# A change to a kernel

A Trainium2 kernel in raw Bass. Each change is traced through the code before it is run; then its result is given, and at the end why.

## The inputs

From the reference program:

~~~python
kernel_name = 'mk_recurrent_d2_jaxref_r8_7d2e1e'
~~~

The reference program's inputs, by name, type and shape:

~~~text
L0_attn_Z: float32 [8, 512, 128]
L0_attn_in_proj_w: float32 [512, 128]
L0_attn_conv_w: float32 [256, 4]
L0_attn_conv_b: float32 [256]
L0_attn_x_proj_w: float32 [40, 256]
L0_attn_dt_proj_w: float32 [256, 8]
L0_attn_dt_proj_b: float32 [256]
L0_attn_A_log: float32 [256, 16]
L0_attn_D: float32 [256]
L0_attn_out_proj_w: float32 [128, 256]
L0_attn_mlp_w1: float32 [512, 128]
L0_attn_mlp_b1: float32 [512]
L0_attn_mlp_w2: float32 [128, 512]
L0_attn_mlp_b2: float32 [128]
L0_attn_norm1_w: float32 [128]
L0_ffn_Wg: float32 [128, 24]
L0_ffn_W1: float32 [24, 128, 512]
L0_ffn_b1: float32 [24, 512]
L0_ffn_W2: float32 [24, 512, 128]
L0_ffn_b2: float32 [24, 128]
L0_ffn_ln_hid_w: float32 [4, 512]
L0_ffn_ln_hid_b: float32 [4, 512]
L0_ffn_ln_out_w: float32 [128]
L0_ffn_ln_out_b: float32 [128]
L1_attn_gamma: float32 [128]
L1_attn_w_qkv: float32 [3072, 128]
L1_attn_w_out: float32 [128, 1024]
L1_ffn_wg: float32 [128, 128]
L1_ffn_we: float32 [128, 128, 128]
~~~

## The kernel

This version passes the check below. Parts that the changes do not touch are left out, as marked.

~~~python
from contextlib import ExitStack
import numpy as np
import concourse.bass as bass
from concourse import mybir
F32 = mybir.dt.float32
BF16 = mybir.dt.bfloat16
U32 = mybir.dt.uint32
ALU = mybir.AluOpType
ACT = mybir.ActivationFunctionType
AX_X = mybir.AxisListType.X
P = 128
B, L, D = 8, 512, 128
# ... lines 13 to 15 left out
DI, DS, DTR, KC = 256, 16, 8, 4
# ... lines 17 to 25 left out
        self.eng, self.sem, self.n = eng, sem, 0
# ... lines 27 to 38 left out
    def sem(self, name):
        return self.ctx.enter_context(self.nc.semaphore(f"{self.tag}_{name}"))
# ... lines 41 to 55 left out
def layernorm_stage(nc, src_dram, xn_dram, x_rows, xn_rows, xnT, ident, tag, loads):
    G = 4
    steps = NT // G
    with ExitStack() as ctx:
# ... lines 60 to 91 left out
        def _(dve):
# ... lines 93 to 95 left out
            for g in range(steps + 1):
                if g < steps:
# ... lines 98 to 106 left out
                    v.tensor_scalar(rstd[:, t], mv[:, t, 1], 1e-5, None, ALU.add).then_inc(var_ready, 1)
# ... lines 108 to 125 left out
        def _(act):
            for g in range(steps + 2):
# ... lines 128 to 131 left out
                if 1 <= g <= steps:
                    act.wait_ge(scale_ready, g)
                    for n in range((g - 1) * G, g * G):
                        ins = nc.scalar.activation(xn_rows[:, n, :], x_rows[:, n, :], ACT.Identity,
                                                   scale=rstd[:, n:n + 1], bias=nm[:, n:n + 1])
                    ins.then_inc(normed, 1)
                if g >= 2:
                    act.wait_ge(turned, g - 1)
                    nc.scalar.activation(xnT[:, g - 2, KC - 1:PAD], pt[:, (g - 2) % 4, :],
                                         ACT.Copy).then_inc(evacuated, 1)
def mamba_input_stage(nc, w, xnT, xT, z, beside):
    with ExitStack() as ctx:
# ... lines 144 to 147 left out
        folded = s.sem("folded")
        product = s.sem("product")
        activated = s.sem("activated")
        block = ctx.enter_context(nc.Block())
        @block.vector
        def _(dve):
            for k in range(KC):
                nc.vector.tensor_tensor(taps[:, k, :], w["in_T"][:, 0:DI], w["conv_rows"][:, k, :],
                                        ALU.mult).then_inc(folded, 1)
            for _ in beside.vector(dve):
                pass
        def tensor_steps(pe):
            yield
            pe.wait_ge(folded, KC)
            for n in range(B * 4):
                b, e = divmod(n, 4)
                if n >= 3:
                    pe.wait_ge(activated, n - 2)
                if e < HALF:
                    for k in range(KC):
                        last = nc.tensor.matmul(pj[:, n % 3, :], taps[:, k, e * P:(e + 1) * P],
                                                xnT[:, b, k:k + L], start=(k == 0), stop=(k == KC - 1))
                else:
                    for k in range(2):
                        at = KC - 1 + (2 * (e - HALF) + k) * P
                        last = nc.tensor.matmul(pj[:, n % 3, k * DI:(k + 1) * DI], xnT[:, b, at:at + P],
                                                w["in_T"][:, DI:2 * DI], start=True, stop=True)
                last.then_inc(product, 1)
                yield
        def scalar_steps(act):
            yield
            for n in range(B * 4):
                b, e = divmod(n, 4)
                act.wait_ge(product, n + 1)
                if e < HALF:
                    nc.scalar.activation(xT[:, e, b * L:(b + 1) * L], pj[:, n % 3, :], ACT.Silu,
                                         bias=w["conv_b"][:, e:e + 1]).then_inc(activated, 1)
                else:
                    t = b * TB + 2 * (e - HALF)
                    nc.scalar.activation(z[:, t:t + 2, :].rearrange("p a b -> p (a b)"), pj[:, n % 3, :],
                                         ACT.Silu).then_inc(activated, 1)
                yield
        @block.tensor
        def _(pe):
            side_by_side(tensor_steps(pe), beside.tensor(pe))
        @block.scalar
        def _(act):
            side_by_side(scalar_steps(act), beside.scalar(act))
def side_by_side(main, beside):
    for _ in main:
        next(beside, None)
    for _ in beside:
        pass
PE_SLOTS, ACT_SLOTS, DVE_SLOTS = 4, 2, 2
def scan_stage(nc, w, xT, z, spare, beside):
    PAIRS = DS // 2
    STEPS = B * PAIRS
    RS = 4
    with ExitStack() as ctx:
        s = Scope(nc, ctx, "sc")
        negA = spare.sb("negA", [P, 2, DS])
        bc3 = s.sb("bc3", [96, 2, L], BF16)
        diagD = spare.sb("diagD", [P, HALF, P])
        dtr = s.sb("dtr", [DTR, L])
        dt = s.sb("dt", [P, 2, 2, L])
        u = s.sb("u", [P, 2, 2, L])
        lost = spare.sb("lost", [P, L])
        logs = s.sb("logs", [P, 2, L])
        rest = logs[0:96, 0, :]
        mid = logs[0:96, 1, :].bitcast(BF16)[:, 0:L]
        dA = s.sb("dA", [P, 4, 2, L])
        st = s.sb("st", [P, RS, 2, L])
        p_b = s.ps("p_b", [P, L])
        p_c = s.ps("p_c", [P, 2, L])
        p_y = s.ps("p_y", [P, TB, DI])
        p_x = s.ps("p_x", [P, L])
        chain = s.sem("chain")
        a_chain = s.sem("a_chain")
        exp_A = s.sem("exp_A")
        neg_A = s.sem("neg_A")
# ... lines 228 to 233 stand in the diff
        mag_read = s.sem("mag_read")
        ln_ready = s.sem("ln_ready")
        dt_done = s.sem("dt_done")
        u_ready = s.sem("u_ready")
        b_ready = s.sem("b_ready")
        b_used = s.sem("b_used")
        c_ready = s.sem("c_ready")
        hc_ready = s.sem("hc_ready")
        hc_used = s.sem("hc_used")
        decay_ready = s.sem("decay_ready")
        scanned = s.sem("scanned")
        diag_D = s.sem("diag_D")
        gated = s.sem("gated")
        y_turned = s.sem("y_turned")
        yT_ready = s.sem("yT_ready")
        block = ctx.enter_context(nc.Block())
        def scalar_steps(act):
            link = Chain(act, a_chain)
            def copy_dt_rank(b):
                act.wait_ge(xp_ready, b + 1)
# ... lines 254 to 259 stand in the diff
                act.wait_ge(bc_done, b + 1)
                if n:
                    act.wait_ge(u_ready, n)
                nc.scalar.activation(dt[:, b % 2, h, :], p_x[:, :], ACT.Relu, bias=w["dt_b"][:, h:h + 1])
# ... lines 264 to 269 stand in the diff
                nc.scalar.activation(xT[:, h, b * L:(b + 1) * L], p_x[:, :], ACT.Copy).then_inc(yT_ready, 1)
# ... lines 271 to 276 stand in the diff
            act.wait_ge(neg_A, 1)
            def decays(i, h):
                b, q = divmod(i, PAIRS)
                m = 2 * i + h
                if q == 0:
                    act.wait_ge(dt_done, 2 * b + h + 1)
                if m >= 4:
                    act.wait_ge(scanned, m - 3)
                for j in range(2):
                    ins = nc.scalar.activation(dA[:, m % 4, j, 1:L], dt[:, b % 2, h, 1:L], ACT.Exp,
                                               scale=negA[:, h, 2 * q + j:2 * q + j + 1])
                ins.then_inc(decay_ready, 1)
            decays(0, 0)
            decays(0, 1)
            copy_dt_rank(1)
            for i in range(STEPS):
# ... lines 293 to 298 stand in the diff
                yield
# ... lines 300 to 306 stand in the diff
                if b and q in (5, 6):
                    take_yT(b - 1, q - 5)
                if b + 2 < B and q == 7:
                    copy_dt_rank(b + 2)
            for h in range(HALF):
                take_yT(B - 1, h)
        def tensor_steps(pe):
            def x_project(b):
                if b:
                    pe.wait_ge(mag_read, 2 * b)
                if b >= 3:
                    pe.wait_ge(yT_ready, 2 * (b - 2))
                for h in range(HALF):
                    ins = nc.tensor.matmul(p_x[0:96 + DTR, :], w["xproj_T"][:, h, :], xT[:, h, b * L:(b + 1) * L],
                                           start=(h == 0), stop=(h == 1))
                ins.then_inc(xp_ready, 1)
            def dt_project(b, h):
                n = 2 * b + h
                pe.wait_ge(dr_copied, b + 1)
                if h == 0:
                    pe.wait_ge(bc_read, b + 1)
                else:
                    pe.wait_ge(mag_read, n)
                nc.tensor.matmul(p_x[:, :], w["dt_T"][:, h * P:(h + 1) * P], dtr[:, :],
                                 start=True, stop=True).then_inc(dt_product, 1)
            def broadcast_b(i, j):
                b, q = divmod(i, PAIRS)
                if q == 0 and j == 0:
                    pe.wait_ge(bc_done, b + 1)
                if i or j:
                    pe.wait_ge(b_used, 2 * i + j)
                n = 2 * q + j
                nc.tensor.matmul(p_b[:, :], w["sel"][:, n * P:(n + 1) * P], bc3[:, b % 2, :], start=True,
                                 stop=True).then_inc(b_ready, 1)
            def broadcast_c(i):
                b, q = divmod(i, PAIRS)
                if i:
                    pe.wait_ge(hc_ready, 2 * i)
                for j in range(2):
                    n = DS + 2 * q + j
                    ins = nc.tensor.matmul(p_c[:, j, :], w["sel"][:, n * P:(n + 1) * P], bc3[:, b % 2, :],
                                           start=True, stop=True)
                ins.then_inc(c_ready, 1)
            def start_y(b):
                if b:
                    pe.wait_ge(gated, b)
                else:
                    pe.wait_ge(diag_D, 1)
                for t in range(TB):
                    for h in range(HALF):
                        nc.tensor.matmul(p_y[:, t, h * P:(h + 1) * P], xT[:, h, b * L + t * P:b * L + (t + 1) * P],
                                         diagD[:, h, :], start=(t % 2 == 0 and h == 0), stop=False)
            def sum_states(i, h):
                b, q = divmod(i, PAIRS)
                if q == 0 and h == 0:
                    start_y(b)
                pe.wait_ge(hc_ready, 2 * i + h + 1)
                for j in range(2):
                    for t in range(TB):
                        ins = nc.tensor.matmul(p_y[:, t, h * P:(h + 1) * P],
                                               st[:, (2 * i + h) % RS, j, t * P:(t + 1) * P], w["ident"],
                                               is_transpose=True, start=False,
                                               stop=(q == PAIRS - 1 and h == 1 and j == 1 and t % 2 == 1))
                ins.then_inc(hc_used, 1)
            def turn_y(b, h):
                pe.wait_ge(gated, b + 1)
                if h:
                    pe.wait_ge(yT_ready, 2 * b + 1)
                else:
                    pe.wait_ge(mag_read, 2 * min(b + 3, B))
                    if b:
                        pe.wait_ge(yT_ready, 2 * b)
                for t in range(TB):
                    ins = nc.tensor.transpose(p_x[:, t * P:(t + 1) * P], z[:, b * TB + t, h * P:(h + 1) * P],
                                              w["ident"])
                ins.then_inc(y_turned, 1)
            x_project(0)
            dt_project(0, 0)
            dt_project(0, 1)
            x_project(1)
            broadcast_b(0, 0)
            for i in range(STEPS):
                b, q = divmod(i, PAIRS)
                broadcast_b(i, 1)
                if b + 1 < B:
                    if q == 1:
                        dt_project(b + 1, 0)
                    if q == 3:
                        dt_project(b + 1, 1)
                if b and q in (5, 6):
                    turn_y(b - 1, q - 5)
                if b + 2 < B and q == 7:
                    x_project(b + 2)
                yield
                if i + 1 < STEPS:
                    broadcast_b(i + 1, 0)
                if i:
                    sum_states(i - 1, 0)
                broadcast_c(i)
                yield
                if i:
                    sum_states(i - 1, 1)
                yield
                yield
                if i % 2:
                    yield
            sum_states(STEPS - 1, 0)
            sum_states(STEPS - 1, 1)
            for h in range(HALF):
                turn_y(B - 1, h)
        def vector_steps(dve):
            link = Chain(dve, chain)
            dve.wait_ge(exp_A, 1)
            nc.vector.tensor_scalar(negA[:, :, :], negA[:, :, :], -1.0, None, ALU.mult).then_inc(neg_A, 1)
            nc.vector.memset(dA[:, :, :, 0:1], 0.0).then_inc(cleared, 1)
# ... lines 422 to 445 stand in the diff
                                        ALU.mult).then_inc(u_ready, 1)
            def gate(b):
                dve.wait_ge(hc_used, 2 * PAIRS * (b + 1))
                t = slice(b * TB, (b + 1) * TB)
                nc.vector.tensor_tensor(z[:, t, :], p_y[:, :, :], z[:, t, :], ALU.mult).then_inc(gated, 1)
            def times_b(i, j):
                b, q = divmod(i, PAIRS)
                dve.wait_ge(b_ready, 2 * i + j + 1)
                if q == 0 and j == 0:
                    dve.wait_ge(u_ready, 2 * b + 2)
                m = 2 * i
                if m >= RS and j == 0:
                    dve.wait_ge(hc_used, m - RS + 2)
                nc.vector.tensor_tensor(st[:, m % RS:m % RS + 2, j, :], u[:, b % 2, :, :],
                                        p_b[:, :].unsqueeze(1).broadcast_to([P, HALF, L]),
                                        ALU.mult).then_inc(b_used, 1)
            def times_c(i, h):
                m = 2 * i + h
                dve.wait_ge(c_ready, i + 1)
# ... lines 465 to 471 stand in the diff
                b, q = divmod(i, PAIRS)
                times_b(i, 0)
                if i:
                    times_c(i - 1, 0)
                if q == 1 and b:
                    gate(b - 1)
                times_b(i, 1)
                if i:
                    times_c(i - 1, 1)
                yield
                dve.wait_ge(b_used, 2 * i + 2)
                for h in range(HALF):
                    m = 2 * i + h
                    dve.wait_ge(decay_ready, m + 1)
                    nc.vector.tensor_tensor_scan(st[:, m % RS, :, :].rearrange("p a b -> p (a b)"),
                                                 dA[:, m % 4, :, :].rearrange("p a b -> p (a b)"),
                                                 st[:, m % RS, :, :].rearrange("p a b -> p (a b)"),
# ... lines 489 to 495 stand in the diff
                if i % 4 == 3:
                    yield
            times_c(STEPS - 1, 0)
            times_c(STEPS - 1, 1)
            gate(B - 1)
        @block.scalar
        def _(act):
            side_by_side(scalar_steps(act), beside.scalar(act))
        @block.tensor
        def _(pe):
            side_by_side(tensor_steps(pe), beside.tensor(pe))
        @block.gpsimd
        def _(pool):
            for _ in beside.pool(pool):
                pass
        @block.vector
        def _(dve):
            side_by_side(vector_steps(dve), beside.vector(dve))
        @block.sync
        def _(sp):
            beside.sync(sp)
def mamba_output_stage(nc, w, yT, xn_rows, s_rows, beside):
    with ExitStack() as ctx:
        s = Scope(nc, ctx, "mo")
        z = s.sb("z", [P, NT, D])
        zT = s.sb("zT", [P, 2, L])
        hT = s.sb("hT", [P, 2, FC, L])
        sq = s.sb("sq", [P, TB, D])
        acc = s.sb("acc", [P, NT])
        eps = s.sb("eps", [P, 1])
        root = s.sb("root", [P, NT])
        p_o = s.ps("p_o", [P, L])
        p_t = s.ps("p_t", [P, 2, L])
        p_h = s.ps("p_h", [P, 3, L])
        p_m = s.ps("p_m", [P, L])
        chain = s.sem("chain")
        projected = s.sem("projected")
        o_used = s.sem("o_used")
        a_chain = s.sem("a_chain")
        eps_set = s.sem("eps_set")
        root_ready = s.sem("root_ready")
        z_ready = s.sem("z_ready")
        z_turned = s.sem("z_turned")
        zT_ready = s.sem("zT_ready")
        h_product = s.sem("h_product")
        h_ready = s.sem("h_ready")
        m_product = s.sem("m_product")
        m_used = s.sem("m_used")
        s_ready = s.sem("s_ready")
        beside.s_ready = s_ready
        block = ctx.enter_context(nc.Block())
        def tensor_steps(pe):
            pe.wait_ge(beside.weights_in, 16 * len(beside.weights))
            for b in range(B):
                if b:
                    pe.wait_ge(o_used, b)
                for j in range(TB):
                    for h in range(HALF):
                        ins = nc.tensor.matmul(p_o[:, j * D:(j + 1) * D], yT[:, h, b * L + j * P:b * L + (j + 1) * P],
                                               w["out_T"][:, h, :], start=(h == 0), stop=(h == 1))
                ins.then_inc(projected, 1)
                yield
            yield
            def hidden(b):
                pe.wait_ge(z_ready, b + 1)
                if b >= 2:
                    pe.wait_ge(zT_ready, b - 1)
                for j in range(TB):
                    ins = nc.tensor.transpose(p_t[:, b % 2, j * P:(j + 1) * P], z[:, b * TB + j, :], w["ident"])
                ins.then_inc(z_turned, 1)
                pe.wait_ge(zT_ready, b + 1)
                for f in range(FC):
                    n = FC * b + f
                    if n >= 3:
                        pe.wait_ge(h_ready, n - 2)
                    nc.tensor.matmul(p_h[:, n % 3, :], w["w1_T"][:, f * P:(f + 1) * P], zT[:, b % 2, :],
                                     start=True, stop=True).then_inc(h_product, 1)
            hidden(0)
            for b in range(B):
                if b + 1 < B:
# ... lines 576 to 585 left out
        def scalar_steps(act):
# ... lines 587 to 593 left out
            def roots(t):
                nc.scalar.activation(root[:, t], acc[:, t], ACT.Sqrt, scale=1.0 / D,
                                     bias=eps[:, 0:1]).then_inc(root_ready, 1)
# ... lines 597 to 602 left out
            for b in range(B):
# ... lines 604 to 606 left out
                nc.scalar.activation(zT[:, b % 2, :], p_t[:, b % 2, :], ACT.Copy).then_inc(zT_ready, 1)
                for f in range(FC):
# ... lines 609 to 612 left out
                    nc.scalar.activation(hT[:, b % 2, f, :], p_h[:, n % 3, :], ACT.Gelu,
                                         bias=w["b1"][:, f:f + 1]).then_inc(h_ready, 1)
# ... lines 615 to 622 left out
        def vector_steps(dve):
# ... lines 624 to 639 left out
            for b in range(B + 1):
                if b < B:
# ... lines 642 to 644 left out
                    nc.vector.tensor_tensor(z[:, t, :], rows(p_o), xn_rows[:, t, :], ALU.add).then_inc(o_used, 1)
# ... lines 646 to 651 left out
            for b in range(B):
                t = slice(b * TB, (b + 1) * TB)
                link(nc.vector.tensor_tensor(s_rows[:, t, :], z[:, t, :],
                                             w["b2"][:, :].unsqueeze(1).broadcast_to([P, TB, D]), ALU.add))
                dve.wait_ge(m_product, b + 1)
                nc.vector.tensor_tensor(s_rows[:, t, :], rows(p_m), s_rows[:, t, :], ALU.add).then_inc(m_used, 1)
# ... lines 658 to 689 left out
def routing_programs(nc, ctx, w, r, xnT, wg, cfg, tag, scratch):
# ... lines 691 to 715 left out
    S = scratch.sb("S", [P, NT])
# ... lines 717 to 788 left out
    def scalar(act):
        yield from [None] * gaps[3]
        act.wait_ge(shifted, 1)
        for t in range(NT):
            nc.scalar.activation(ex[:, t, :], lg[:, t, :], ACT.Exp, bias=nmx[:, t:t + 1],
# ... lines 794 to 796 left out
        if r.GT is not None:
            for b in range(B):
                act.wait_ge(g_turned, b + 1)
                nc.scalar.activation(gate_rows(r.GT, b * TB, TB), p_l[0:E, b % 2, :], ACT.Copy).then_inc(g_copied, 1)
    def vector(dve):
        link = Chain(dve, chain)
# ... lines 803 to 814 left out
        v.tensor_tensor(d21[:, :], mx[:, :, 1], mx[:, :, 0], ALU.subtract)
# ... lines 816 to 822 left out
        for i in range(steps):
            for k in range(2):
                ins = v.tensor_tensor(acc[k][:, i + 1, :], acc[k][:, i, :],
                                      m[k][:, i * groups:(i + 1) * groups, :].rearrange("p a b -> p (a b)"), ALU.add)
# ... lines 827 to 837 left out
        for k in range(2):
# ... lines 839 to 845 left out
            link(v.tensor_reduce(loc[:, k, :], ex[:, :, :], AX_X, ALU.add))
        link(v.tensor_scalar(valid[:, :, :], loc[:, :, :], float(C), None, ALU.is_lt))
        if split:
            link(v.scalar_tensor_tensor(out=lo[:, :, :], in0=lo_e[:, :, :], scalar=float(C), in1=loc[:, :, :],
                                        op0=ALU.mult, op1=ALU.add))
            link(v.tensor_tensor(lo[:, :, :], lo[:, :, :], valid[:, :, :], ALU.mult))
            link(v.tensor_scalar(rows[:, :, :], valid[:, :, :], -1000.0, 1000.0, ALU.mult, ALU.add))
            link(v.tensor_tensor(lo[:, :, :], lo[:, :, :], rows[:, :, :], ALU.add))
# ... lines 854 to 863 left out
        link(v.scalar_tensor_tensor(out=rows[:, :, :], in0=idx[:, :, :], scalar=float(row), in1=loc[:, :, :],
                                    op0=ALU.mult, op1=ALU.add))
        link(v.tensor_tensor(rows[:, :, :], rows[:, :, :], valid[:, :, :], ALU.mult))
        if groups > 1:
            for k in range(2):
                ins = v.tensor_tensor(rows[:, k, :].rearrange("p (a b) -> p a b", b=groups),
                                      rows[:, k, :].rearrange("p (a b) -> p a b", b=groups),
                                      w["group_base"][:, 0:groups].unsqueeze(1).broadcast_to([P, steps, groups]),
                                      ALU.add)
# ... lines 873 to 876 left out
        link(v.tensor_tensor(den[:, :], g[:, 0, :], g[:, 1, :], ALU.add))
# ... lines 878 to 886 left out
        link(v.tensor_tensor(tabf[:, :, :], tabf[:, :, :], pt[:, :, 1, :], ALU.add))
        link(v.tensor_copy(r.tab[:, :, :], tabf[:, :, :]))
        if r.GT is not None:
            link(v.tensor_tensor(ex[:, :, :], m[0][:, :, :], bcast(r.wk[:, 0, :], E), ALU.mult))
            link(v.tensor_tensor(lg[:, :, :], m[1][:, :, :], bcast(r.wk[:, 1, :], E), ALU.mult))
            v.tensor_tensor(ex[:, :, :], ex[:, :, :], lg[:, :, :], ALU.add).then_inc(g_ready, 1)
        yield
    return Programs(tensor, scalar, vector)
class Moe0Experts:
# ... lines 896 to 984 left out
    def pool(self, pool):
# ... lines 986 to 1005 left out
        def weigh(u):
# ... lines 1007 to 1012 left out
            nc.gpsimd.tensor_tensor(ro, ro, self.w["ln_b"][:, g, :], ALU.add).then_inc(self.weighted, 1)
# ... lines 1014 to 1116 left out
    def scalar(self, act):
        nc, bank, ro = self.nc, self.bank, self.ro
        def copy_turned(e):
            act.wait_ge(self.piece_made, 5 * e + 1)
            nc.scalar.activation(self.xgT[:, e % 2, :], bank[:, 5 * e % 2, 0:HG * CP], ACT.Copy).then_inc(
                self.piece_read, 1)
        copy_turned(0)
        for e in range(E0):
            if e >= 2:
                act.wait_ge(self.stored1[e % 2], 16 * (e // 2))
            for h in range(HG):
                k = 5 * e + 1 + h
                act.wait_ge(self.piece_made, k + 1)
                nc.scalar.activation(self.out1[:, e % 2, h, :], bank[0:CP, k % 2, :], ACT.Copy).then_inc(
# ... lines 1131 to 1136 left out
        def diagonals(t):
            if t < NT:
                if t >= 2:
                    act.wait_ge(self.biased, t - 1)
                for k in range(2):
                    ins = nc.scalar.activation(self.diag[:, t % 2, k, :], self.w["ident"], ACT.Copy,
# ... lines 1143 to 1148 left out
        for u in range(self.UNITS + 4):
# ... lines 1150 to 1154 left out
            if 2 <= u < self.UNITS + 2:
# ... lines 1156 to 1159 left out
                for t in range(2 * n, 2 * n + 2):
                    nc.scalar.activation(ro[:, t % 6, :], self.hb[:, t % 4, :], ACT.Identity,
                                         scale=self.rstd[:, t:t + 1], bias=self.nm[:, t:t + 1]).then_inc(
                                             self.centred, 1)
            yield
            if 1 <= u <= self.UNITS:
                act.wait_ge(self.var_ready, 2 * u)
                t = slice(2 * u - 2, 2 * u)
                nc.scalar.activation(self.rstd[:, t], self.mv[:, t, 1], ACT.Ln, bias=self.eps[:, 0:1]).then_inc(
# ... lines 1169 to 1171 left out
            if u < self.UNITS:
                for t in range(2 * u, 2 * u + 2):
# ... lines 1174 to 1177 left out
                    nc.scalar.activation(self.hb[:, t % 4, :], bank[:, t % 2, :], ACT.Copy).then_inc(
# ... lines 1179 to 1182 left out
        def copy_out(e):
# ... lines 1184 to 1186 left out
            nc.scalar.activation(self.out2[:, e % 2, :, :].rearrange("p a b -> p (a b)"), bank[0:CP, 1, :],
                                 ACT.Copy).then_inc(self.out2_ready, 1)
        for e in range(E0):
            for h in range(HG):
# ... lines 1191 to 1194 left out
                nc.scalar.activation(self.rT[:, n % 3, :], bank[:, 0, 0:FC * CP], ACT.Copy).then_inc(self.rT_ready, 1)
# ... lines 1196 to 1200 left out
    def vector(self, dve):
        nc, r, v = self.nc, self.r, self.nc.vector
        link = Chain(dve, self.chain)
        v.memset(self.eps[:, :], 1e-6).then_inc(self.eps_set, 1)
        yield from [None] * (DVE_SLOTS * (E0 + 1))
        for u in range(self.UNITS + 4):
# ... lines 1207 to 1212 left out
            if 1 <= u <= self.UNITS:
# ... lines 1214 to 1217 left out
                link(v.scalar_tensor_tensor(out=half, in0=self.mv[:, t, 1], scalar=1e-6, in1=half,
                                            op0=ALU.add, op1=ALU.mult))
                link(v.scalar_tensor_tensor(out=y, in0=half, scalar=1.5, in1=y, op0=ALU.add, op1=ALU.mult))
# ... lines 1221 to 1223 left out
class Moe0Output:
# ... lines 1225 to 1282 left out
    def weigh_on_pool(self, pool, q):
# ... lines 1284 to 1289 left out
        nc.gpsimd.tensor_tensor(o, o, w["ln_out_b"][:, :].unsqueeze(1).broadcast_to([P, 4, D]),
                                ALU.add).then_inc(self.weighted, 1)
# ... lines 1292 to 1302 left out
    def scalar(self, act):
# ... lines 1304 to 1308 left out
        def centre(t):
            nc.scalar.activation(self.o[:, t, :], self.o[:, t, :], ACT.Identity, scale=self.rstd[:, t:t + 1],
                                 bias=self.nm[:, t:t + 1]).then_inc(self.centred, 1)
# ... lines 1312 to 1327 left out
    def vector(self, dve):
        r, v, w = self.r, self.nc.vector, self.w
        link = Chain(dve, self.chain)
# ... lines 1331 to 1336 left out
        for u in range(2 * B):
            for t in range(2 * u, 2 * u + 2):
# ... lines 1339 to 1341 left out
                link(v.scalar_tensor_tensor(out=self.o[:, t, :], in0=self.yk[:, t % 4, 0, :],
                                            scalar=r.wk[:, 0, t:t + 1], in1=self.bank[:, j * D:(j + 1) * D],
                                            op0=ALU.mult, op1=ALU.add))
                v.scalar_tensor_tensor(out=self.o[:, t, :], in0=self.yk[:, t % 4, 1, :], scalar=r.wk[:, 1, t:t + 1],
                                       in1=self.o[:, t, :], op0=ALU.mult, op1=ALU.add).then_inc(self.combined, 1)
            pair = slice(2 * u, 2 * u + 2)
            dve.wait_ge(self.combined, 2 * u + 2)
            link(v.tensor_tensor(self.o[:, pair, :], self.o[:, pair, :], self.xn_rows[:, pair, :], ALU.add))
# ... lines 1350 to 1355 left out
            ins = v.tensor_scalar(self.nm[:, pair], self.mv[:, pair, 1], 1e-6, None, ALU.add)
# ... lines 1357 to 1365 left out
        for c in (2, 3):
# ... lines 1367 to 1370 left out
            v.tensor_tensor(o, o, w["ln_out_b"][:, :].unsqueeze(1).broadcast_to([P, 8, D]),
                            ALU.add).then_inc(self.weighted, 1)
        dve.wait_ge(self.x_in, 16)
        for c in range(4):
# ... lines 1375 to 1378 left out
            link(v.tensor_tensor(self.x_rows[:, t, :], self.x_rows[:, t, :], self.o[:, t, :], ALU.add))
# ... lines 1380 to 1384 left out
def attention_input_stage(nc, w, xn_dram, x_rows, xn_rows, xaT, M, N, loads):
    with ExitStack() as ctx:
# ... lines 1387 to 1438 left out
        def _(dve):
            link = Chain(dve, chain)
            v = nc.vector
            for g in range(B + 2):
                if g < B:
# ... lines 1444 to 1449 left out
                    v.tensor_scalar(rstd[:, tiles(g)], mv[:, tiles(g), 1], 1e-5, None, ALU.add).then_inc(var_ready, 1)
# ... lines 1451 to 1514 left out
        def _(act):
            act.wait_ge(consts_in, 16 * len(loads))
            for g in range(B + 5):
# ... lines 1518 to 1520 left out
                if 1 <= g <= B:
                    act.wait_ge(scale_ready, g)
                    for t in range((g - 1) * TB, g * TB):
                        ins = nc.scalar.activation(xn_rows[:, t, :], x_rows[:, t, :], ACT.Identity,
                                                   scale=rstd[:, t:t + 1], bias=nm[:, t:t + 1])
# ... lines 1526 to 1529 left out
                if 2 <= g <= B + 1:
# ... lines 1531 to 1534 left out
                    nc.scalar.activation(xnT[:, b % 2, :], p_n[:, b % 2, :], ACT.Copy).then_inc(evacuated, 1)
                if 3 <= g <= B + 2:
                    b = g - 3
                    act.wait_ge(a_turned, b + 1)
                    nc.scalar.activation(xaT[:, b, :], p_a[:, b % 2, :], ACT.Copy, scale=w["gamma"]).then_inc(
                        xaT_ready, 1)
                if 3 <= g <= 6:
# ... lines 1542 to 1544 left out
                    nc.scalar.activation(dst, p_w[:, n % 2, :], ACT.Copy,
                                         scale=SCALE if n < 2 else 1.0).then_inc(fold_copied, 1)
                if g >= 5:
# ... lines 1548 to 1551 left out
                    nc.scalar.activation(xn_rows[:, tiles(b), :].rearrange("p a d -> p (a d)"), p_l[:, b % 2, :],
                                         ACT.Copy).then_inc(lg_copied, 1)
def attention_stage(nc, w, xaT, M, N, s_rows, beside):
    NI = B * NH
    BANKS = [(3,), (2, 0), (1,)]
    with ExitStack() as ctx:
# ... lines 1558 to 1659 left out
        def scalar_steps(act):
            def copy_query(n):
# ... lines 1662 to 1664 left out
                nc.scalar.activation(qT[:, n % 3, :], p_q[:, :], ACT.Copy).then_inc(q_copied, 1)
            def copy_value(k):
# ... lines 1667 to 1671 left out
                nc.scalar.activation(V[:, b % 2, t, half * 512:(half + 1) * 512], value_bank(k),
                                     ACT.Copy).then_inc(v_copied, 1)
            def exps(n):
# ... lines 1675 to 1678 left out
                for k, tiles in enumerate(BANKS):
                    act.wait_ge(maxed, 3 * n + k + 1)
                    for i in tiles:
                        bank, c = SIM_AT[i]
                        K = (i + 1) * P
                        ins = nc.scalar.activation(pr[:, n % 2, bank, c:c + K], p_s[:, bank, c:c + K], ACT.Exp,
                                                   bias=nmx[:, n % 2, i:i + 1], accum_out=sums[:, n % 3, i:i + 1])
# ... lines 1686 to 1698 left out
        def vector_steps(dve):
# ... lines 1700 to 1709 left out
            def add_head(n):
# ... lines 1711 to 1713 left out
                for i in range(TB):
# ... lines 1715 to 1717 left out
                    else:
                        ins = v.scalar_tensor_tensor(out=o, in0=p_o[:, i, :], scalar=sums[:, n % 3, i:i + 1], in1=o,
                                                     op0=ALU.mult, op1=ALU.add)
# ... lines 1721 to 1752 left out
class Moe1:
# ... lines 1754 to 1783 left out
        self.S, self.d21, self.nmx, self.den = (s.sb(n, [P, NT]) for n in ("S", "d21", "nmx", "den"))
# ... lines 1785 to 1838 left out
    def pool(self, pool):
        nc, r, w = self.nc, self.r, self.w
        link = Chain(pool, self.p_chain)
        iota = w["iota"]
        for c in range(self.NC):
# ... lines 1844 to 1849 left out
            for i in range(c * TB, (c + 1) * TB):
                for k in range(2):
                    if i == 0:
                        ins = nc.gpsimd.tensor_copy(self.acc[k][:, 0, :], self.m[k][:, 0, :])
                    else:
                        ins = nc.gpsimd.tensor_tensor(self.acc[k][:, i, :], self.acc[k][:, i - 1, :],
                                                      self.m[k][:, i, :], ALU.add)
# ... lines 1857 to 1957 left out
    def scalar(self, act):
        nc = self.nc
        yield from [None] * self.EXP_STEP
        for t in range(NT):
            if t % TB == 0:
                act.wait_ge(self.shifted, t // TB + 1)
            nc.scalar.activation(self.lg[:, t, :], self.lg[:, t, :], ACT.Exp, bias=self.nmx[:, t:t + 1],
# ... lines 1965 to 1970 left out
        def copy_turned(q):
# ... lines 1972 to 1974 left out
            nc.scalar.activation(self.xgT[:, q % 2, :], self.bank[:, 0:2 * P], ACT.Copy).then_inc(self.xT_ready, 1)
        copy_turned(0)
        for q in range(self.NP):
# ... lines 1978 to 1980 left out
            nc.scalar.activation(self.out[:, q % 4, :, :].rearrange("p i d -> p (i d)"), self.bank[:, 2 * D:4 * D],
                                 ACT.Copy).then_inc(self.copied, 1)
# ... lines 1983 to 1991 left out
    def vector(self, dve):
        r, v = self.r, self.nc.vector
        link = Chain(dve, self.chain)
# ... lines 1995 to 2006 left out
        def split_index():
# ... lines 2008 to 2012 left out
            v.tensor_tensor(self.d21[:, :], mx[:, :, 1], mx[:, :, 0], ALU.subtract).then_inc(self.split, 1)
        def place(n):
# ... lines 2015 to 2020 left out
            link(v.tensor_reduce(self.loc[:, k, t], self.ex[:, :, :], AX_X, ALU.add))
# ... lines 2022 to 2034 left out
        def locate():
            valid, lo, loc = self.valid, self.lo, self.loc
            link(v.tensor_scalar(valid[:, :, :], loc[:, :, :], float(C1), None, ALU.is_lt))
            link(v.scalar_tensor_tensor(out=lo[:, :, :], in0=self.lo_e[:, :, :], scalar=float(C1), in1=loc[:, :, :],
                                        op0=ALU.mult, op1=ALU.add))
            link(v.tensor_tensor(lo[:, :, :], lo[:, :, :], valid[:, :, :], ALU.mult))
            link(v.tensor_scalar(rows[:, :, :], valid[:, :, :], -1000.0, 1000.0, ALU.mult, ALU.add))
            v.tensor_tensor(lo[:, :, :], lo[:, :, :], rows[:, :, :], ALU.add).then_inc(self.lo_ready, 1)
            dve.wait_ge(self.lo_ready, 1)
            link(v.scalar_tensor_tensor(out=rows[:, :, :], in0=self.idx[:, :, :], scalar=float(C1), in1=loc[:, :, :],
                                        op0=ALU.mult, op1=ALU.add))
            link(v.tensor_tensor(rows[:, :, :], rows[:, :, :], valid[:, :, :], ALU.mult))
            link(v.tensor_copy(r.back[:, :, :], rows[:, :, :]))
        def gates():
# ... lines 2049 to 2051 left out
            link(v.tensor_tensor(den[:, :], g[:, 0, :], g[:, 1, :], ALU.add))
# ... lines 2053 to 2058 left out
        def table():
            dve.wait_ge(self.tabled, self.NC)
            link(v.tensor_scalar(self.tabf[:, :], self.bank[:, 0:self.HI], float(NT), None, ALU.mult))
            link(v.tensor_tensor(self.tabf[:, :], self.tabf[:, :], self.bank[:, self.HI:2 * self.HI], ALU.add))
            v.tensor_copy(r.tab[:, 0, :], self.tabf[:, :]).then_inc(self.tab_ready, 1)
        def combine(u):
            for t in range(2 * u, 2 * u + 2):
# ... lines 2066 to 2068 left out
                v.scalar_tensor_tensor(out=o, in0=self.yk[:, t % 4, 1, :], scalar=r.wk[:, 1, t:t + 1], in1=o,
                                       op0=ALU.mult, op1=ALU.add).then_inc(self.combined, 1)
# ... lines 2071 to 2090 left out
        for b in range(B):
# ... lines 2092 to 2095 left out
            v.tensor_tensor(self.x_rows[:, t, :], self.x_rows[:, t, :], self.o[:, t, :], ALU.add).then_inc(
# ... lines 2097 to 2253 left out
~~~

## The check

Each version is built for the chip and then run in the instruction-level simulator with its race detector on. The run must end, and the outputs must be finite and agree with the reference within bounds. A version can fail by a data race, a semaphore race, a deadlock, NaN or inf, wrong values, a read of memory that it has not written, or a refusal by the build. The simulator fills memory that was never written with NaN and refuses most reads of bytes that still belong to an earlier tile.

## Change 1, to the kernel above

~~~diff
--- before.py
+++ after.py
@@ -228,6 +228,9 @@
         cleared = s.sem("cleared")
         xp_ready = s.sem("xp_ready")
         dr_copied = s.sem("dr_copied")
+        hi_copied = s.sem("hi_copied")
+        mid_copied = s.sem("mid_copied")
+        sum_ready = s.sem("sum_ready")
         bc_read = s.sem("bc_read")
         bc_done = s.sem("bc_done")
         dt_product = s.sem("dt_product")
@@ -254,6 +257,15 @@
                 if b:
                     act.wait_ge(dt_product, 2 * b)
                 nc.scalar.activation(dtr[:, :], p_x[96:96 + DTR, :], ACT.Copy).then_inc(dr_copied, 1)
+            def copy_hi(b):
+                act.wait_ge(xp_ready, b + 1)
+                if b >= 2:
+                    act.wait_ge(c_ready, PAIRS * (b - 1))
+                nc.scalar.activation(bc3[:, b % 2, :], p_x[0:96, :], ACT.Copy).then_inc(hi_copied, 1)
+            def copy_mid(b):
+                act.wait_ge(bc_read, b + 1)
+                nc.scalar.activation(mid, rest, ACT.Copy)
+                nc.scalar.activation(bc3[32:64, b % 2, :], rest[32:64, :], ACT.Copy).then_inc(mid_copied, 1)
             def softplus_logs(b, h):
                 n = 2 * b + h
                 act.wait_ge(dt_product, n + 1)
@@ -264,6 +276,7 @@
                 nc.scalar.activation(lost[:, :], p_x[:, :], ACT.Abs, bias=w["dt_b"][:, h:h + 1]).then_inc(mag_read, 1)
                 act.wait_ge(mag_read, n + 1)
                 link(nc.scalar.activation(logs[:, 0, :], lost[:, :], ACT.Exp, scale=-1.0))
+                nc.scalar.activation(lost[:, :], logs[:, 0, :], ACT.Identity, bias=1.0).then_inc(sum_ready, 1)
                 nc.scalar.activation(logs[:, 1, :], logs[:, 0, :], ACT.Ln, bias=1.0).then_inc(ln_ready, 1)
             def take_yT(b, h):
                 act.wait_ge(y_turned, 2 * b + h + 1)
@@ -271,6 +284,8 @@
             nc.scalar.preload_act_table_set("natural_log_exp_and_others")
             nc.scalar.activation(negA[:, :, :], w["A_log"][:, :, :], ACT.Exp).then_inc(exp_A, 1)
             copy_dt_rank(0)
+            copy_hi(0)
+            copy_mid(0)
             softplus_logs(0, 0)
             softplus_logs(0, 1)
             act.wait_ge(cleared, 1)
@@ -293,6 +308,10 @@
                 b, q = divmod(i, PAIRS)
                 if i + 1 < STEPS:
                     decays(i + 1, 0)
+                if b + 1 < B and q == 0:
+                    copy_hi(b + 1)
+                if b + 1 < B and q == 1:
+                    copy_mid(b + 1)
                 yield
                 if i + 1 < STEPS:
                     decays(i + 1, 1)
@@ -300,7 +319,7 @@
                 if i % 4 == 3:
                     yield
                 if b + 1 < B:
-                    if q == 1:
+                    if q == 2:
                         softplus_logs(b + 1, 0)
                     if q == 4:
                         softplus_logs(b + 1, 1)
@@ -422,24 +441,22 @@
             for h in range(HALF):
                 ins = nc.vector.tensor_scalar(diagD[:, h, :], w["ident"], w["D"][:, h:h + 1], None, ALU.mult)
             ins.then_inc(diag_D, 1)
-            def split_bc(b):
-                dve.wait_ge(dr_copied, b + 1)
-                hi = bc3[:, b % 2, :]
-                link(nc.vector.tensor_copy(hi, p_x[0:96, :]))
-                nc.vector.tensor_tensor(rest, p_x[0:96, :], hi, ALU.subtract).then_inc(bc_read, 1)
-                dve.wait_ge(bc_read, b + 1)
-                link(nc.vector.tensor_copy(mid, rest))
-                nc.vector.tensor_copy(bc3[32:64, b % 2, :], mid[32:64, :])
+            def split_rest(b):
+                dve.wait_ge(hi_copied, b + 1)
+                nc.vector.tensor_tensor(rest, p_x[0:96, :], bc3[:, b % 2, :], ALU.subtract).then_inc(bc_read, 1)
+            def split_low(b):
+                dve.wait_ge(mid_copied, b + 1)
                 nc.vector.tensor_tensor(bc3[64:96, b % 2, :], rest[64:96, :], mid[64:96, :],
                                         ALU.subtract).then_inc(bc_done, 1)
                 dve.wait_ge(bc_done, b + 1)
             def softplus(b, h):
                 n = 2 * b + h
                 em = logs[:, 0, :]
+                dve.wait_ge(sum_ready, n + 1)
+                link(nc.vector.scalar_tensor_tensor(out=lost[:, :], in0=lost[:, :], scalar=-1.0, in1=em,
+                                                    op0=ALU.add, op1=ALU.subtract))
                 dve.wait_ge(ln_ready, n + 1)
-                link(nc.vector.tensor_scalar(lost[:, :], em, 1.0, 1.0, ALU.add, ALU.subtract))
-                link(nc.vector.tensor_tensor(lost[:, :], em, lost[:, :], ALU.subtract))
-                link(nc.vector.tensor_tensor(lost[:, :], lost[:, :], logs[:, 1, :], ALU.add))
+                link(nc.vector.tensor_tensor(lost[:, :], logs[:, 1, :], lost[:, :], ALU.subtract))
                 nc.vector.tensor_tensor(dt[:, b % 2, h, :], dt[:, b % 2, h, :], lost[:, :], ALU.add).then_inc(dt_done, 1)
                 dve.wait_ge(dt_done, n + 1)
                 nc.vector.tensor_tensor(u[:, b % 2, h, :], dt[:, b % 2, h, :], xT[:, h, b * L:(b + 1) * L],
@@ -465,7 +482,8 @@
                 dve.wait_ge(scanned, m + 1)
                 nc.vector.tensor_tensor(st[:, m % RS, :, :], st[:, m % RS, :, :], p_c[:, :, :],
                                         ALU.mult).then_inc(hc_ready, 1)
-            split_bc(0)
+            split_rest(0)
+            split_low(0)
             for h in range(HALF):
                 softplus(0, h)
             for i in range(STEPS):
@@ -489,7 +507,9 @@
                                                  0.0, ALU.mult, ALU.add).then_inc(scanned, 1)
                 if b + 1 < B:
                     if q == 0:
-                        split_bc(b + 1)
+                        split_rest(b + 1)
+                    if q == 1:
+                        split_low(b + 1)
                     if q in (3, 6):
                         softplus(b + 1, (q - 3) // 3)
                 yield
~~~

### Trace

1. The hunks, in order.
 - Semaphores `hi_copied`, `mid_copied`, `sum_ready` are added.
 - ScalarE gains `copy_hi` (p_x[0:96] to bc3) and `copy_mid` (rest to mid, then to bc3[32:64]).
 - `softplus_logs` gains an Identity that writes `lost`, incrementing `sum_ready`.
 - The prologue calls `copy_hi(0)` and `copy_mid(0)`.
 - The loop calls them for b+1 at q = 0 and q = 1.
 - `softplus_logs(b+1, 0)` moves from q 1 to q 2.
 - VectorE's `split_bc` becomes `split_rest` (q 0) and `split_low` (q 1), and `softplus` gets a new formula.

2. Removed waits. `split_bc` waited on `dr_copied`, which kept its read of p_x behind ScalarE's read of the same bank. Can VectorE now read p_x beside ScalarE? `split_rest` waits `hi_copied >= b + 1`. On ScalarE `copy_dt_rank(b)` always precedes `copy_hi(b)`: in the prologue for 0; before the loop, then i=0, for 1; q=7 of block b-2, then q=0 of block b-1, for the rest. The ScalarE queue is strict FIFO, so by `hi_copied` both reads of p_x are behind. The next ScalarE read of p_x waits on `dt_product`, behind `bc_read`. No bank meeting.

3. TensorE overwriting p_x. `dt_project(b,0)` waits `dr_copied` and `bc_read >= b+1`. The subtract that gives `bc_read` itself waited on `hi_copied`, so both new readers of p_x[0:96] are done. `dt_project(b,1)` waits on `mag_read`, as before.

4. bc3 slot reuse. `copy_hi(2)` writes slot 0, last read by block 0. Its wait is `c_ready >= PAIRS * (b - 1)` = 8, the increment of `broadcast_c(7)`. The `broadcast_b` matmuls of block 0 were issued earlier on TensorE, whose matmuls complete in program order by the Trainium skill's PSUM page. For b=7 the wait is 48, the last `broadcast_c` of block 5. Slot 1 at b=1 is unused. The earlier VectorE write of bc3[64:96] is behind a `bc_done` that ScalarE has already waited for in `softplus_logs`.

5. Inside one split. `copy_hi` fills rows 0:96; `split_rest` reads them all; `copy_mid` overwrites rows 32:64 only after `bc_read >= b + 1`. `mid_copied` sits on the second of two activations. Does it also cover the first, which writes `mid`? ScalarE is strict FIFO, and `decays` relies on the same form: two activations, the increment on the second, the scan reading both. `split_low` then reads rest[64:96] and mid[64:96] and writes bc3[64:96], disjoint from 32:64. The three row groups hold high, middle and low parts as before: bc3[32:64] is the bf16 copy of `rest`, the same rounding that `mid` gets.

6. Aliases. `rest` is logs[:,0], `mid` lies in logs[:,1]. Could `split_rest(b+1)` overwrite logs[:,0] while ScalarE reads it? The readers are the Identity and the Ln of n = 2b+1; VectorE has waited `ln_ready >= 2b+2` in `softplus(b,1)`, and the Identity precedes the Ln. Could `copy_mid(b+1)` overwrite logs[:,1] while VectorE reads it? That read is wrapped in `link` and comes before `split_rest(b+1)`, whose `bc_read` ScalarE awaits. In the other direction, the Exp and Ln of `softplus_logs(b+1,0)` come after `act.wait_ge(bc_done, b + 1)`, the increment of `split_low`, so `rest` and `mid` are consumed.

7. `lost`. Abs writes it, `mag_read` is waited for, Exp reads it under `link`, then Identity rewrites it. The link separates read and rewrite. VectorE touches it only after `sum_ready >= n+1`. The following Abs waits `u_ready >= n`; `u_ready` is behind the last use of `lost`, since `dt_done` comes from the add that reads it. VectorE reads `em` while Ln reads it too: two SBUF reads, harmless.

8. Arithmetic. Identity gives fl(1+em). The fused op gives (lost - 1) - em, and the next gives ln - that, equal to ln + em - ((1+em) - 1), the old expression. The operand order of `in0=lost, scalar=-1.0, op0=ADD, op1=SUBTRACT, in1=em` is right. An immediate bias of 1.0 is already used by the Ln. The Trainium skill's ScalarE page says cheap functions such as copy and identity appear in every table set, so no switch threatens.

9. Operand rules. New ScalarE operands are SBUF, or a PSUM read into bf16 SBUF; no narrow PSUM write appears. `split_rest` has one PSUM input and one SBUF input. In `split_low` both inputs start at partition 64. Three semaphores are small growth; the total cannot be formed from the printed lines.

10. Deadlock, prologue. ScalarE: exp_A, `copy_dt_rank(0)`, `copy_hi(0)` after `xp_ready` 1, then `copy_mid(0)` on `bc_read` 1. VectorE needs `exp_A` and `hi_copied` 1, both already issued by ScalarE. `split_low(0)` gives `bc_done` 1. TensorE gets `dr_copied` 1 and `bc_read` 1, and `dt_product` frees `softplus_logs(0,0)`. VectorE's `softplus(0,0)` gives `u_ready` 1 for the next. TensorE's `x_project(1)` waits `mag_read` 2 and feeds `copy_dt_rank(1)`. It runs through.

11. Deadlock, middle block b=3. At i=24 ScalarE issues `decays(25,0)` on `scanned` 47, then `copy_hi(4)` on `xp_ready` 5 (TensorE i=23) and `c_ready` 24 (`broadcast_c(23)`, needing `hc_ready` 46 from VectorE i=23). VectorE at i=24 scans, then takes `hi_copied` 5. At i=25 ScalarE's `decays(26,0)` needs `scanned` 49, then `copy_mid(4)` needs `bc_read` 5 from VectorE i=24. VectorE i=25 then needs `decay_ready` for i=25, issued before, and `mid_copied` 5. At i=26 `softplus_logs(4,0)` needs `bc_done` 5 (VectorE i=25) and `dt_product` 9 (TensorE i=25, needing `bc_read` 5). Could TensorE's `dt_project(4,1)` at i=27 starve on `mag_read` 9? ScalarE i=26 supplies it. VectorE's `softplus(4,0)` runs at i=27, after it. No cycle.

12. Last block: b+1 < B fails at b=7, so nothing is left waiting. The yield counts are unchanged. The `beside` bodies are partly left out; the new waits are on work at the same or an earlier scan step.

13. Weighing. The riskiest new access is ScalarE's write of bc3 in `copy_hi`, against TensorE reads two blocks back; `act.wait_ge(c_ready, PAIRS * (b - 1))` closes it. The reuse of `rest` and `mid` by the moved `softplus_logs` is closed by the `bc_done` wait. No fault is found, so a pass is forecast, with the unseen `beside` interleaving the remaining doubt.

Verdict before the run: it passes the check (chance of passing: 88 in 100).

### Result

The version passed the check. It also gave the right result on a Trainium2 chip.

## Why change 1 passed

A near version failed with a data race:

~~~text
RaceCondition: Single-core race (core 0)
WRITE(sc_bc3) without proper synchronization with prior op READ(sc_bc3) which is PE instruction #1429, but this WRITE is only synchronized with PE instructions through #1418.
Prior Instruction I-4269 :  PE Matmult out=[dt.float32@sc_p_c_set+512:[[1024, 128], [1, 512]]] in=[dt.bfloat16@sc_bc3_set:[[1024, 96], [1, 512]], dt.bfloat16@mamba_sel_set+3968:[[4096, 96], [1, 128]]] start_tensor_calc=True stop_tensor_calc=True tile_size=(128, 128) tile_position=(0, 0)  update:S[sc_c_ready]++1
[cut]
~~~

From that version to this one:

~~~diff
--- before.py
+++ after.py
@@ -258,4 +258,8 @@
                     act.wait_ge(dt_product, 2 * b)
                 nc.scalar.activation(dtr[:, :], p_x[96:96 + DTR, :], ACT.Copy).then_inc(dr_copied, 1)
+            def copy_hi(b):
+                act.wait_ge(xp_ready, b + 1)
+                if b >= 2:
+                    act.wait_ge(c_ready, PAIRS * (b - 1))
                 nc.scalar.activation(bc3[:, b % 2, :], p_x[0:96, :], ACT.Copy).then_inc(hi_copied, 1)
             def copy_mid(b):
@@ -281,4 +285,5 @@
             nc.scalar.activation(negA[:, :, :], w["A_log"][:, :, :], ACT.Exp).then_inc(exp_A, 1)
             copy_dt_rank(0)
+            copy_hi(0)
             copy_mid(0)
             softplus_logs(0, 0)
@@ -304,4 +309,6 @@
                 if i + 1 < STEPS:
                     decays(i + 1, 0)
+                if b + 1 < B and q == 0:
+                    copy_hi(b + 1)
                 if b + 1 < B and q == 1:
                     copy_mid(b + 1)
~~~

The weakest place is ScalarE's `copy_hi`, which writes `bc3[:, b % 2, :]` while TensorE may still read that slot for block b-2. The line that holds it is `act.wait_ge(c_ready, PAIRS * (b - 1))`. For b=2 it is 8, reached only by `broadcast_c(7)`; for b=7 it is 48, reached by `broadcast_c(47)`, the end of block 5.

In the near version the same copy stood inside `copy_dt_rank`, called as `copy_dt_rank(b + 2)` at q 7, with no such wait. It had only `xp_ready` and `dt_product`. `x_project(b + 2)` is issued at q 7 before `broadcast_c(i)`, so neither orders that read.

The message fits. The read has `sel` offset 3968 = 31 × 128, and 31 = DS + 2·7 + 1, the second matmul of a q 7 `broadcast_c`. Likely #1418 is the last `x_project` matmul: one `broadcast_b`, eight `sum_states` transposes and two `broadcast_c` matmuls then end at #1429, if no neighbouring stage adds matmuls between.

The deciding rule comes from the code and message: a write to a reused slot must be ordered behind the slot's last reader, here by a wait on the semaphore `c_ready` that this reader raises. Moving the call to q 0 of the next block places it one scan step after the step that issues that read; how long the wait then lasts is not shown.

The trace in hindsight. The forecast was right. Step 4 decided it: it named the reuse of the slot two blocks back and computed 8 and 48, both correct on recount, and step 13 named that access as the riskiest, which is where the near version failed. Steps 2, 3, 6, 7 and 11 recount correctly: for b=3, `scanned` 47 and 49, `xp_ready` 5, `c_ready` 24, `hc_ready` 46 and `dt_product` 9.



Step 5 rested partly on likeness to `decays` for the increment on the second activation; the pass settles it for the checker, and the correct chip run agrees. Step 12 rested on `beside` bodies that are partly left out; the finished run settles that doubt. Step 9 left the semaphore total unformed, and the build accepted it.

To carry over. When a copy into a double-buffered slot moves to another engine or earlier in the loop, find the slot's last reader two blocks back and check that the writer is ordered behind it, as here by a wait on the semaphore which that reader raises, at the count of the block's last step; a wait on an earlier instruction of the reader's queue does not cover it.
